# A change to a kernel

A Trainium2 kernel in raw Bass. Each change is traced through the code before it is run; then its result is given, and at the end why.

## The inputs

The reference program's inputs, by name, type and shape:

~~~text
x: float32 [8, 256, 256]
ctx_2048: float32 [8, 256, 512]
itok_Bx1_68_817: int32 [8, 1]
mask_BxS2_fk1: float32 [8, 256]
mask_BxS2_ik0: int32 [8, 256]
mask_BxS2_if0: int32 [8, 256]
L0_attn_wq_w: float32 [256, 256]
L0_attn_wk_w: float32 [256, 256]
L0_attn_wv_w: float32 [256, 256]
L0_attn_q_norm_w: float32 [256]
L0_attn_k_norm_w: float32 [256]
L0_attn_alpha_w: float32 [1, 16384]
L0_attn_theta_w: float32 [1, 16384]
L0_attn_eta_w: float32 [1, 16384]
L0_attn_mem_w0: float32 [512, 256]
L0_attn_mem_w1: float32 [256, 512]
L0_attn_mem_ln_w: float32 [256]
L0_xattn_W_src: float32 [512, 512]
L0_xattn_b_src: float32 [512]
L0_xattn_W_tgt: float32 [256, 256]
L0_xattn_b_tgt: float32 [256]
L0_xattn_W_out: float32 [256, 512]
L0_xattn_b_out: float32 [256]
L0_ffn_Wg: float32 [8, 256, 256]
L0_ffn_Wu: float32 [8, 256, 256]
L0_ffn_Wd: float32 [8, 256, 256]
L0_ffn_Wr: float32 [256, 8]
L0_ffn_temperature: float32 [1]
L1_attn_W_toP: float32 [256, 128]
L1_attn_W_U: float32 [256, 128, 4]
L1_attn_W_F: float32 [256, 128]
L1_attn_W_V: float32 [128, 4]
L1_attn_W_lam: float32 [128, 64]
L1_attn_B_mat: float32 [128, 64]
L1_attn_C_mat: float32 [64, 128]
L1_attn_W_fromP: float32 [128, 256]
L1_xattn_b: float32 [256]
L1_ffn_router_w: float32 [32, 256]
L1_ffn_router_bias: float32 [32]
L1_ffn_gate_w: float32 [32, 128, 256]
L1_ffn_up_w: float32 [32, 128, 256]
L1_ffn_down_w: float32 [32, 256, 128]
L1_ffn_sgate_w: float32 [512, 256]
L1_ffn_sup_w: float32 [512, 256]
L1_ffn_sdown_w: float32 [256, 512]
L2_attn_Wq: float32 [256, 256]
L2_attn_Wk: float32 [256, 256]
L2_attn_Wv: float32 [256, 256]
L2_attn_Wo: float32 [256, 256]
L2_attn_ln_w: float32 [256]
L2_attn_ln_b: float32 [256]
L2_xattn_b: float32 [1]
L2_ffn_w_gate: int32 [768, 256]
L2_ffn_w_up: int32 [768, 256]
L2_ffn_w_down: int32 [256, 768]
L3_attn_Wq: float32 [256, 256]
L3_attn_bq: float32 [256]
L3_attn_Wk: float32 [256, 256]
L3_attn_bk: float32 [256]
L3_attn_Wv: float32 [256, 256]
L3_attn_bv: float32 [256]
L3_attn_Wo: float32 [256, 256]
L3_attn_bo: float32 [256]
L3_attn_Wq_lsr: float32 [16, 16, 32]
L3_attn_Wk_lsr: float32 [16, 16, 32]
L3_xattn_W_in: float32 [256, 256]
L3_xattn_b_in: float32 [256]
L3_xattn_g_res: float32 [256]
L3_xattn_g_init: float32 [512]
L3_ffn_w1: float32 [256, 1024]
L3_ffn_b1: float32 [1024]
L3_ffn_w2: float32 [1024, 256]
L3_ffn_b2: float32 [256]
~~~

## The kernel

This version passes the check below. Parts that the changes do not touch are left out, as marked.

~~~python
import math
from contextlib import ExitStack
from itertools import chain
import numpy as np
import concourse.bass as bass
# ... lines 6 to 11 stand in the diff
P = 128
B, S, D = 8, 256, 256
N = B * S
NT = N // P
NG = 4
GT = N // NG
NEG = -1.0e30
PHASES = tuple(range(12))
MISC = [("ident", 128), ("ones", 128), ("half0", 128), ("half1", 128), ("tri", 128), ("iota", 256),
        ("pcol", 2), ("m16", 8), ("m32", 4), ("evo", 512), ("causal", 256), ("mhalf", 16), ("onesrow", 256)]
WCOLS = {
    0: [("wq", 512), ("wk", 512), ("wv", 512), ("gw", 768), ("qn", 256), ("kn", 256)],
    1: [("wsrc", 2048), ("wtgt", 512), ("wout", 1024), ("bk", 2), ("bt", 2), ("bv", 256), ("bo", 256)],
    2: [("wr", 16), ("temp", 1)],
    3: [("wp", 256), ("wu", 1024), ("wf", 256), ("wv", 4), ("wlam", 64), ("bm", 64), ("cm", 128), ("wfrom", 256)],
    4: [("b", 256)],
    5: [("rw", 64), ("rb", 32), ("sg", 1024), ("su", 1024), ("sd", 1024)],
# ... lines 29 to 31 left out
    9: [("wq", 512), ("wk", 512), ("wv", 512), ("wo", 512), ("bq", 2), ("bk", 2), ("bv", 256), ("bo", 256),
        ("lq", 256), ("lk", 256)],
    10: [("win", 512), ("bin", 256), ("gres", 256), ("ginit", 256), ("lt", 512)],
    11: [("w1", 2048), ("w2", 2048), ("b1", 8), ("b2", 256)],
}
STATE = [("w0T", 1024), ("w1", 1024), ("w1T", 1024), ("ln", 256)]
def total(cols):
    return sum(c for _, c in cols)
class Engine:
    def __init__(self, sem):
        self.sem, self.n, self.items, self.seen = sem, 0, [], {}
    def wait(self, *after):
        for t in after:
            if t is None:
                continue
            if isinstance(t, list):
# ... lines 48 to 50 left out
            if self.seen.get(sem.name, 0) < v:
                self.seen[sem.name] = v
                self.items.append((None, sem, v))
    def __call__(self, fn, *after, inc=True):
        self.wait(*after)
        if inc:
            self.n += 1
        self.items.append((fn, self.sem if inc else None, 1))
        return (self.sem, self.n) if inc else None
    def now(self):
        return (self.sem, self.n) if self.n else None
    def play(self, eng):
        for fn, sem, v in self.items:
            if fn is None:
                eng.wait_ge(sem, v)
            else:
                ins = fn(eng)
                if sem is not None:
# ... lines 69 to 72 left out
class Slot:
    def __init__(self, ap):
        self.ap, self.free, self.done = ap, None, None
class Ring:
    def __init__(self, aps):
        self.slots, self.i = [a if isinstance(a, Slot) else Slot(a) for a in aps], 0
    def take(self):
        s = self.slots[self.i % len(self.slots)]
        self.i += 1
        return s
def program(nc, a, out):
    with ExitStack() as ctx:
# ... lines 85 to 88 left out
        V, A, G, T, SP = (Engine(sem(n)) for n in ("s_dve", "s_act", "s_pool", "s_pe", "s_sp"))
        banks = [Slot(ctx.enter_context(nc.psum_tensor(f"ps{i}", [P, 512], F32))[:, :]) for i in range(8)]
        X = sb("X", NT * D)[:, :].rearrange("p (t d) -> p t d", d=D)
        XN = sb("XN", NT * D)[:, :].rearrange("p (t d) -> p t d", d=D)
        XT = sb("XT", 2 * N)[:, :].rearrange("p (k n) -> p k n", k=2)
# ... lines 94 to 96 left out
        SML = sb("SML", 1024)
        SCRN = 14848
        SCR = sb("SCR", SCRN)
# ... lines 100 to 105 left out
        C = carve(CST, MISC)
        ident, ones = C["ident"], C["ones"]
        def scratch(start=0):
            at = [start]
            def get(cols):
                at[0] += cols
                assert at[0] <= SCRN, at[0]
                return SCR[:, at[0] - cols:at[0]]
            return get
        f_x, f_c = [Flow(sem(f"f_x{g}")) for g in range(NG)], Flow(sem("f_c"))
# ... lines 116 to 119 left out
        def dma(flow, dst, src, *after):
            flow.n += 16
            SP.wait(*after)
            SP.items.append((lambda e: e.dma_start(dst, src), flow.sem, 16))
            return (flow.sem, flow.n)
        def mm(ps, lhsT, rhs, start, stop, *after, inc=False):
            return T(lambda e: e.matmul(ps, lhsT, rhs, start=start, stop=stop), *after, inc=inc)
        def group(ps, pairs, *after, inc=True):
            for i, (l, r) in enumerate(pairs):
                t = mm(ps, l, r, i == 0, i == len(pairs) - 1, *(after if i == 0 else ()),
                       inc=inc and i == len(pairs) - 1)
            return t
        def tr(ps, src, *after, inc=False):
            return T(lambda e: e.transpose(ps, src, ident), *after, inc=inc)
        def tt(q, o, i0, i1, op, *after):
            return q(lambda e: e.tensor_tensor(o, i0, i1, op), *after)
        def ts(q, o, i0, s1, s2, op0, op1, *after):
            if op1 is None:
                return q(lambda e: e.tensor_scalar(o, i0, s1, None, op0), *after)
            return q(lambda e: e.tensor_scalar(o, i0, s1, s2, op0, op1), *after)
        def stt(o, i0, s, i1, op0, op1, *after):
            return V(lambda e: e.scalar_tensor_tensor(o, i0, s, i1, op0, op1), *after)
# ... lines 142 to 144 left out
        def act(o, i, f, *after, bias=0.0, scale=1.0, acc=None):
            if acc is None:
                return A(lambda e: e.activation(o, i, f, bias=bias, scale=scale), *after)
            return A(lambda e: e.activation(o, i, f, bias=bias, scale=scale, accum_out=acc), *after)
        def cp(q, o, i, *after):
            if q is A:
                return A(lambda e: e.activation(o, i, ACT.Copy), *after)
            return q(lambda e: e.tensor_copy(o, i), *after)
        def red(o, i, op, *after, absolute=False):
            if absolute:
                return V(lambda e: e.tensor_reduce(o, i, AX.X, op, apply_absolute_value=True), *after)
            return V(lambda e: e.tensor_reduce(o, i, AX.X, op), *after)
# ... lines 157 to 189 left out
        sml = SML[:, 160:1024]
# ... lines 191 to 195 left out
        class Norm:
            def __init__(self, turn):
                self.tx, self.tn, self.turn, self.age, self.rs = [None] * NG, [None] * NT, turn, {}, {}
            def ready(self, g, *after):
                self.age[g] = 0
                self.rs[g] = stats(X, 4 * g, 1e-5, V.now(), *after)
            def scale(self, g):
# ... lines 203 to 220 left out
        class Store:
            def ready(self, g, *after):
                dma(f_o, out[:, 4 * g:4 * g + 4, :], X[:, 4 * g:4 * g + 4, :], *after)
            def scale(self, g):
                pass
            tick = lambda self: None
        ring_now, now, nxt = [None], [None], [None]
# ... lines 228 to 243 left out
        def turn_tiles(src, g, ring, *after):
            done = []
# ... lines 246 to 252 left out
        def tok(t):
            return slice(t * P, (t + 1) * P)
        def psum(*which):
            return Ring([banks[i] for i in which])
        def l0_attn(w, tw):
            R = psum(*range(8))
            tx, tn = begin(R)
# ... lines 260 to 265 left out
            w1 = st["w1"].rearrange("p (k n) -> p k n", k=2)
# ... lines 267 to 357 left out
            R, RG, RF = psum(6, 7), psum(0, 1, 2, 3, 4), psum(5)
            first = keys(0, RG)
# ... lines 360 to 406 left out
            for c in range(4):
# ... lines 408 to 491 left out
                b1, b0 = [], []
# ... lines 493 to 527 left out
                got = []
# ... lines 529 to 568 left out
            for g in range(NG):
# ... lines 570 to 580 left out
                pairs = []
# ... lines 582 to 605 left out
        def attend(get, nh, dk, dh, prep, q_of, k_of, v_of, mask_of, qscale, scale, post, causal=False):
            RS, RT, RO = psum(0, 1), psum(2, 3), psum(4, 5)
            QM = Ring([get(256) for _ in range(4)])
            SM = Ring([get(512).rearrange("p (q k) -> p q k", q=2) for _ in range(4)])
            PB = Ring([get(512).rearrange("p (q k) -> p q k", q=2) for _ in range(4)])
            PT = Ring([get(512).rearrange("p (k q) -> p k q", k=2) for _ in range(3)])
            MX = Ring([sml[:, 4 * i:4 * i + 4] for i in range(6)])
            RW = Ring([sml[:, 32 + 32 * i:32 + 32 * i + 2 * nh] for i in range(2)])
            RC = Ring([sml[:, 96 + 32 * i:96 + 32 * i + 2 * nh] for i in range(2)])
            items = [(b, h) for b in range(B) for h in range(nh)]
# ... lines 616 to 621 left out
            def finish(g):
                for _ in g:
                    pass
            def mask_q(b, h):
                if h == 0:
                    finish(preps[b])
                src, tq = q_of(b, h)
                d = QM.take()
                qm[(b, h)] = (d, ts(G, d.ap, src, hm[:, h % per:h % per + 1], qscale, ALU.mult, ALU.mult, d.free, tq))
            def scores(b, h):
# ... lines 632 to 636 left out
                for q in range(2):
                    t = mm(s.ap[:, q * 256:q * 256 + kn[q]], d.ap[:, tok(q)], kk[:, 0:kn[q]], True, True, s.free, tq, tk,
                           inc=q == 1)
                d.free = t
                m, sm, rw = MX.take(), SM.take(), rowsum[b]
                src = s.ap.rearrange("p (q k) -> p q k", q=2)
# ... lines 643 to 654 left out
            def turn(b, h):
# ... lines 656 to 658 left out
                last = [(k, q) for k in range(2) for q in range(2) if k * P < kn[q]]
                for k, q in last:
                    t = tr(r.ap[:, k * 256 + q * P:k * 256 + (q + 1) * P], pb.ap[:, q, tok(k)], r.free, u,
                           inc=(k, q) == last[-1])
# ... lines 663 to 671 left out
            def value(b, h):
# ... lines 673 to 679 left out
                first, end = h * dh % 32 == 0, (h + 1) * dh % 32 == 0
# ... lines 681 to 683 left out
                for i, (k, q0) in enumerate(steps):
                    t = mm(dst[:, q0:256], va[k], pt.ap[:, k, q0:256], first and i == 0, end and i == 1, o.free, u, tv,
                           inc=i == 1)
# ... lines 687 to 734 left out
        def project(OB, OT, R, fr):
            r = R.take()
            for k in range(2):
                for q in range(2):
                    t = tr(r.ap[:, k * 256 + q * P:k * 256 + (q + 1) * P], OB[:, q, tok(k)], r.free, fr["scaled"],
                           inc=k + q == 2)
# ... lines 741 to 744 left out
        def l0_xattn(w, tw):
            R = psum(6, 7)
            get = scratch()
            tx, tn = begin(R)
# ... lines 749 to 805 left out
            def post(b, o, rc, t, v):
# ... lines 807 to 814 left out
                ub = tt(G, xx, xx, rows(w["bo"], 2), ALU.add, tn[2 * b + 1], tw)
# ... lines 816 to 826 left out
        def ctx_attention(w, tw, nh):
            R = psum(6, 7)
            get = scratch()
            tx, tn = begin(R)
# ... lines 831 to 841 left out
            else:
                mi = get(2048).bitcast(I32)
                t_i = dma(f_d[0], mi, a["ik0_row"])
                u = cp(V, amask, mi, t_i)
                u = ts(V, amask, amask, -NEG, NEG, ALU.mult, ALU.add, u)
                t_am = ts(V, amask, amask, w["b"], None, ALU.add, None, u, tw)
            KB, VB = (by_two(get, 2, 512, 2) for _ in range(2))
            if nh == 16:
                VM = Ring([get(1024).rearrange("p (e k s) -> p e k s", e=2, k=2) for _ in range(2)])
            OB, OTs = (get(512).rearrange("p (k s) -> p k s", k=2) for _ in range(2))
# ... lines 852 to 859 left out
            dh = 256 // nh
            def prep(b):
                k, v, tl = ld[b]
                if nh == 16:
# ... lines 864 to 872 left out
            def q_of(b, h):
                return XT[:, h * dh // P, b * 256:(b + 1) * 256], tx[b // 2]
            def k_of(b, h):
                return cur[b][0].ap[:, h * dh // P, :], cur[b][2]
            def v_of(b, h):
                c = 32 * (h * dh // 32)
                v = cur[b][1].ap
                return [(v[:, h % 2, k, c:c + 32] if nh == 16 else v[:, k, c:c + 32]) for k in range(2)], cur[b][3]
            def post(b, o, rc, t, v):
                for s in cur[b][0:2]:
                    s.free = t
                if b + 2 < B:
                    load(b + 2)
                yield
                yield from unturn(o, rc, nh, OTs, OB, R, fr, t, v)
                xx = X[:, 2 * b:2 * b + 2, :]
                fr["ob"] = tt(G, xx, xx, OB, ALU.add, fr["scaled"], tn[2 * b + 1])
                ended.append((b, fr["ob"]))
                if nh == 8 and 8 in PHASES and 2 <= b:
# ... lines 892 to 898 stand in the diff
            SB = Ring([get(512) for _ in range(2)])
# ... lines 900 to 928 stand in the diff
                    for i in range(2):
                        t = group(r.ap[:, i * 256:(i + 1) * 256],
                                  [(hb.ap[:, m, (2 * h + i) * P:(2 * h + i + 1) * P], wd(m)) for m in range(nh)],
                                  r.free, th)
                    if col is None:
                        i0 = 4 * g + 2 * h
                        xx = X[:, i0:i0 + 2, :].rearrange("p t d -> p (t d)")
                        r.free = tt(V, xx, xx, r.ap, ALU.add, t, last_x[i0], last_x[i0 + 1])
                        last_x[i0] = last_x[i0 + 1] = r.free
                    else:
                        for i in range(2):
                            i0 = 4 * g + 2 * h + i
# ... lines 941 to 960 stand in the diff
            return dma(flow, RING[:, s0 * 768:(s0 + per) * 768], a[name][:, n, :], *after)
        l0e = {}
        def load_l0_experts(which, *after):
            if 2 in PHASES:
                for n in which:
                    l0e[n] = ring_expert("l0e", n, 2, *after)
        l1e = {}
        def load_l1_experts(*after):
            if 5 in PHASES:
                for n in range(16):
                    l1e[n] = ring_expert("l1e", n, 1, *after)
        def top_mask(vals, n, k, mask, *after):
            m8 = sml[:, 600:728].rearrange("p (t e) -> p t e", e=8)
# ... lines 974 to 982 left out
            return ts(V, mask, mask, -2.0, None, ALU.is_equal, None, u2)
        def l0_ffn(w, tw):
            R = psum(4, 5, 6, 7)
            get = scratch()
            tx, tn = begin(R)
            wr = w["wr"].rearrange("p (k n) -> p k n", k=2)
            it = sml[:, 0:1]
            z, inh, ds, zn, wt = (get(128) for _ in range(5))
            three = lambda x: x.rearrange("p (t e) -> p t e", e=8)
            fbp = get(16 * 14).rearrange("p (t e) -> p t e", e=14)
            msk = get(16 * 14).rearrange("p (t e) -> p t e", e=14)
            weight = []
            def route():
                u0 = V(lambda e: e.reciprocal(it, w["temp"]), tw)
                um = V(lambda e: e.memset(fbp[:, :, 8:14], -1.0))
                for g in range(NG):
                    tx[g]
                b = R.take()
                for t_ in range(NT):
                    t = group(b.ap[:, 8 * t_:8 * t_ + 8], [(XT[:, k, tok(t_)], wr[:, k, :]) for k in range(2)],
                              b.free, tx[t_ // 4], tw)
                b.free = u = ts(V, z, b.ap[:, 0:128], it, None, ALU.mult, None, t, u0)
                yield
                us = act(inh, z, ACT.Sigmoid, u)
                lo = 0.5 - math.log(4.0 / 3.0)
                u = ts(V, ds, inh, -1.0 / math.e, None, ALU.add, None, us)
                u = act(ds, ds, ACT.Abs, u)
                ue = act(wt, ds, ACT.Exp, u, scale=-1.0 / 0.1)
                uf = act(fbp[:, :, 0:8], three(ds), ACT.Exp, u, scale=-1.0 / 0.3)
                yield
                u = ts(V, zn, inh, float(np.float32(lo)), None, ALU.is_ge, None, us)
                u = stt(zn, inh, 0.5, zn, ALU.is_le, ALU.mult, u)
                uw = tt(V, wt, wt, zn, ALU.mult, u, ue)
                um = yield from top_mask(fbp, 8, 2, msk, uf, um)
                u = tt(V, three(ds), fbp[:, :, 0:8], msk[:, :, 0:8], ALU.mult, um)
                yield
                c1, c2, c3 = sml[:, 16:32], sml[:, 32:48], sml[:, 48:64]
                u = red(c1, three(ds), ALU.add, u)
                u = ts(V, c1, c1, 1e-8, None, ALU.max, None, u)
                u = V(lambda e: e.reciprocal(c1, c1), u)
                u = tt(V, three(ds), three(ds), bc(c1, 8), ALU.mult, u)
                u1 = red(c2, three(wt), ALU.add, uw)
                u1 = ts(V, c3, c2, 1e-8, None, ALU.is_lt, None, u1)
                yield
                u2 = ts(V, c2, c3, -1.0, 1.0, ALU.mult, ALU.add, u1)
                u = tt(V, three(ds), three(ds), bc(c3, 8), ALU.mult, u, u1)
                u2 = tt(V, three(wt), three(wt), bc(c2, 8), ALU.mult, u2)
                u = tt(V, wt, wt, ds, ALU.add, u, u2)
                yield
                u = red(c1, three(wt), ALU.add, u)
                u = ts(V, c1, c1, 1e-8, None, ALU.max, None, u)
# ... lines 1034 to 1047 stand in the diff
            tx, tn = begin(R)
            wp = w["wp"].rearrange("p (k n) -> p k n", k=2)
            wu = w["wu"].rearrange("p (k a n) -> p k a n", k=2, a=4)
            wf = w["wf"].rearrange("p (k n) -> p k n", k=2)
            tT, lam, ui, sT = get(2048), get(2048), get(2048), get(2048)
            FG = Ring([get(512) for _ in range(2)])
            TT = Ring([get(512) for _ in range(2)])
            cuts = [slice(g * GT, (g + 1) * GT) for g in range(NG)]
            tlam, tu = [], []
            for g in range(NG):
                xs = [XT[:, k, cuts[g]] for k in range(2)]
                b = R.take()
                t = group(b.ap, [(wp[:, k, :], xs[k]) for k in range(2)], b.free, tx[g], tw)
                b.free = u = cp(V, tT[:, cuts[g]], b.ap, t)
                for i in range(4):
                    b = R.take()
                    t = group(b.ap, [(wu[:, k, i, :], xs[k]) for k in range(2)], b.free)
                    b.free = u = stt(tT[:, cuts[g]], b.ap, w["wv"][:, i:i + 1], tT[:, cuts[g]], ALU.mult, ALU.add, t, u)
                b = R.take()
                t = group(b.ap, [(wf[:, k, :], xs[k]) for k in range(2)], b.free)
# ... lines 1068 to 1070 left out
                f.free = t = mm(b.ap[0:64, :], w["wlam"], f.ap, True, True, v, b.free, inc=True)
                b.free = v = act(lam[0:64, cuts[g]], b.ap[0:64, :], ACT.Sigmoid, t)
                b = R.take()
                t = mm(b.ap[0:64, :], w["bm"], tT[:, cuts[g]], True, True, u, b.free, inc=True)
                b.free = u2 = cp(A, ui[0:64, cuts[g]], b.ap[0:64, :], t)
# ... lines 1076 to 1080 left out
                t = mm(b.ap, w["cm"][0:64, :], sT[0:64, cuts[g]], True, True, us, b.free, inc=True)
                q = TT.take()
                b.free = u = tt(V, q.ap, tT[:, cuts[g]], b.ap, ALU.add, t, q.free)
                for h in range(2):
                    b = R.take()
                    for i in range(2):
                        t = mm(b.ap[:, i * 256:(i + 1) * 256], q.ap[:, tok(2 * h + i)], w["wfrom"], True, True, u,
                               b.free, inc=True)
                    xx = X[:, 4 * g + 2 * h:4 * g + 2 * h + 2, :].rearrange("p t d -> p (t d)")
                    b.free = u = tt(V, xx, xx, b.ap, ALU.add, t, tn[4 * g + 3])
# ... lines 1091 to 1093 left out
        def l1_ffn(w, tw):
            R = psum(4, 5, 6, 7)
            get = scratch()
            tx, tn = begin(R)
            rw = w["rw"].rearrange("p (k n) -> p k n", k=2)
            sc = get(16 * 36).rearrange("p (t e) -> p t e", e=36)
            msk = get(16 * 36).rearrange("p (t e) -> p t e", e=36)
            lg = get(512).rearrange("p (t e) -> p t e", e=32)
            c1 = sml[:, 16:32]
            weight = []
            def route():
                yield
                for g in range(NG):
                    tx[g]
                b = R.take()
                for t_ in range(NT):
                    t = group(b.ap[:, 32 * t_:32 * t_ + 32], [(XT[:, k, tok(t_)], rw[:, k, :]) for k in range(2)],
                              b.free, tx[t_ // 4], tw)
                um = V(lambda e: e.memset(sc[:, :, 32:36], -1.0))
                b.free = u = tt(V, lg, b.ap.rearrange("p (t e) -> p t e", e=32), rows(w["rb"], 16), ALU.add, t)
                u1 = red(c1, lg, ALU.max, u)
                yield
                u = tt(V, lg, lg, bc(c1, 32), ALU.subtract, u1)
                u = act(lg, lg, ACT.Exp, u)
                yield
                u1 = red(c1, lg, ALU.add, u)
                u1 = V(lambda e: e.reciprocal(c1, c1), u1)
                u = tt(V, sc[:, :, 0:32], lg, bc(c1, 32), ALU.mult, u1)
                um = yield from top_mask(sc, 32, 4, msk, u, um)
                u = tt(V, lg, sc[:, :, 0:32], msk[:, :, 0:32], ALU.mult, um)
                yield
                u = red(c1, lg, ALU.add, u)
                u = ts(V, c1, c1, 1e-12, None, ALU.max, None, u)
                u = V(lambda e: e.reciprocal(c1, c1), u)
                weight.append(tt(V, lg, lg, bc(c1, 32), ALU.mult, u))
# ... lines 1129 to 1149 stand in the diff
        def quantise(dst, src, nb, kind, work, *after):
            top, floor, bits = kind
            big, small = work
            am, s, r = (small.ap[:, i * nb:(i + 1) * nb] for i in range(3))
            y, m = (big.ap[:, i * 1024:i * 1024 + nb * 128].rearrange("p (b n) -> p b n", b=nb) for i in range(2))
            u = red(am, src, ALU.max, small.free, *after, absolute=True)
            u = ts(V, s, am, 1.0 / top, None, ALU.mult, None, u)
            u = V(lambda e: e.reciprocal(r, s), u)
            yield
            for i in range(nb):
                u1 = act(y[:, i, :], src[:, i, :], ACT.Copy, u, big.free, scale=r[:, i:i + 1])
            yield
            u = ts(V, m.bitcast(I32), y.bitcast(I32), 0x7F800000, None, ALU.bitwise_and, None, u1, big.free)
            u = ts(V, m, m, floor, 1.5 * 2.0 ** (23 - bits), ALU.max, ALU.mult, u)
            yield
            u = tt(G, y, y, m, ALU.add, u)
            u = tt(G, y, y, m, ALU.subtract, u)
            yield
            for i in range(nb):
                u1 = act(dst[:, i, :], y[:, i, :], ACT.Copy, u, scale=s[:, i:i + 1])
# ... lines 1170 to 1172 left out
        def quantise_weights(work):
            for n in ("wq", "wk", "wv", "wo"):
                w4 = W[6][n].rearrange("p (b n) -> p b n", n=128)
                w6[n] = yield from quantise(w4, w4, 4, E4, work, w_tok[6])
                yield
        def l2_attn(w, tw):
            R = RG = psum(*range(8))
            get = scratch()
            _, tn = begin(RG)
            sm = [Slot(sml[:, 24 * i:24 * i + 24]) for i in range(6)]
            work = [(Slot(get(2048) if i < 5 else RING[:, 10240:12288]), sm[i]) for i in range(6)]
            wT = RING[:, 8192:10240].rearrange("p (i k n) -> p i k n", i=4, k=2)
            sets = [Slot(x) for x in (RING[:, 0:4096], RING[:, 4096:8192], WA[1][:, 64:4160], get(4096))]
            if not w6:
                for _ in quantise_weights(work[0]):
                    pass
            tws, tx = [], {}
            for i, n in enumerate(("wq", "wk", "wv", "wo")):
                w3 = w[n].rearrange("p (o n) -> p o n", o=2)
                b = RG.take()
                for k in range(2):
                    for o in range(2):
                        t = tr(b.ap[:, k * 256 + o * P:k * 256 + (o + 1) * P], w3[:, o, tok(k)], b.free, w6[n],
                               inc=k + o == 2)
# ... lines 1197 to 1216 left out
            def batch(b_, i):
# ... lines 1218 to 1244 left out
                blk = parts["qk"].rearrange("p (b n) -> p b n", n=128)
# ... lines 1246 to 1248 left out
                for c in range(2):
                    b = R.take()
                    for k in range(2):
                        for q in range(2):
                            t = tr(b.ap[:, k * 256 + q * P:k * 256 + (q + 1) * P], QK[:, q, c, tok(k)], b.free, u,
                                   inc=k + q == 2)
# ... lines 1255 to 1271 left out
                for k in range(2):
                    for q in range(2):
                        t = tr(b.ap[:, k * 256 + q * P:k * 256 + (q + 1) * P], PB[:, q, tok(k)], b.free, u2,
                               inc=k + q == 2)
# ... lines 1276 to 1287 left out
                u = yield from quantise(ob, ob, 4, E4, wk, u)
                yield
                b = R.take()
                for k in range(2):
                    for q in range(2):
                        t = tr(b.ap[:, k * 256 + q * P:k * 256 + (q + 1) * P], OB[:, q, tok(k)], b.free, u,
                               inc=k + q == 2)
                b.free = u = cp(A, parts["ot"], b.ap, t, st.free)
                yield
                b = R.take()
                for q in range(2):
                    t = group(b.ap[:, q * 256:(q + 1) * 256], [(OT[:, k, tok(q)], wT[:, 3, k, :]) for k in range(2)],
# ... lines 1300 to 1307 left out
            while b_ < B or running:
                for chain in groups:
                    if chain and next(chain[0], "end") == "end":
                        chain.pop(0)
                for g in running[:]:
                    if next(g, "end") == "end":
                        running.remove(g)
                tick()
                if b_ < B and len(running) < 4 and b_ // 2 in tx:
                    running.append(batch(b_, b_ % 4))
                    b_ += 1
        l2w = {}
        def dequantise(n, parts):
            c = 4608 // parts
            l2w[0] = ts(G, RING[:, n * c:(n + 1) * c], W[8]["wi"].bitcast(I32)[:, n * c:(n + 1) * c],
                        float(np.float32(1.0 / 127.0)), None, ALU.mult, None, w_tok[8])
        def l2_ffn(w, tw):
            R = psum(*range(8))
            get = scratch()
            tx, tn = begin(R)
            if not l2w:
                dequantise(0, 1)
            wf = RING[:, 0:4608]
# ... lines 1331 to 1338 stand in the diff
            tx, tn = begin(R)
            w3 = {n: w[n].rearrange("p (k n) -> p k n", k=2) for n in ("wq", "wk", "wv", "wo")}
            lsr = {"wq": w["lq"].rearrange("p (k n) -> p k n", k=2), "wk": w["lk"].rearrange("p (k n) -> p k n", k=2)}
            F = by_two(get, 2, 512, 2)
            QB, KB = (Ring([RING[:, o + 1024 * i:o + 1024 * (i + 1)].rearrange("p (m s) -> p m s", m=4) for i in range(2)])
                      for o in (8192, 10240))
            VM = Ring([get(1024).rearrange("p (e k s) -> p e k s", e=2, k=2) for _ in range(2)])
            VB = by_two(get, 1, 512, 2)
            junk = Ring([get(512)])
            OB, OT, OTs = (get(512).rearrange("p (k s) -> p k s", k=2) for _ in range(3))
            evo = C["evo"].rearrange("p (e s) -> p e s", e=2)
            cur, fr = {}, {}
            def prep(b):
                tx[b // 2]
                sl = slice(b * 256, (b + 1) * 256)
                slots, tqk = [], []
                for n, bias, ring in (("wq", "bq", QB), ("wk", "bk", KB)):
                    f, dst = F.take(), ring.take()
                    r = R.take()
                    for m in range(2):
                        t = group(r.ap[:, m * 256:(m + 1) * 256], [(w3[n][:, k, tok(m)], XT[:, k, sl]) for k in range(2)],
                                  r.free, tx[b // 2], tw)
                    for m in range(2):
                        u = ts(V, f.ap[:, m, :], r.ap[:, m * 256:(m + 1) * 256], w[bias][:, m:m + 1], None, ALU.add,
# ... lines 1363 to 1365 left out
                    got = []
                    for hh in range(2):
                        r = R.take()
                        for i in range(2):
                            m = 2 * i + hh
                            o = 64 * hh
                            t = mm(r.ap[:, i * 256:(i + 1) * 256], lsr[n][o:o + 64, m // 2, :], f.ap[o:o + 64, m // 2, :],
                                   True, True, u, r.free, inc=True)
                        r.free = v = evac(dst.ap.rearrange("p (i e) s -> p e i s", e=2)[:, hh, :, :],
                                          r.ap.rearrange("p (i s) -> p i s", i=2), t, dst.free)
                        got.append(v)
                        yield
                    f.free = t
                    slots.append(dst)
                    tqk.append(got)
                vm, v = VM.take(), VB.take()
                r = R.take()
                for m in range(2):
                    t = group(r.ap[:, m * 256:(m + 1) * 256],
                              [(XT[:, i, tok(2 * b + m)], w3["wv"][:, i, :]) for i in range(2)], r.free)
# ... lines 1386 to 1396 left out
            def post(b, o, rc, t, v):
# ... lines 1398 to 1405 left out
                ub = tt(G, xx, xx, rows(w["bo"], 2), ALU.add, tn[2 * b + 1], tw)
# ... lines 1407 to 1428 left out
        def l3_xattn(w, tw):
# ... lines 1430 to 1433 left out
            tx, tn = begin(R)
# ... lines 1435 to 1460 left out
            tx, held = {}, {}
            def residual(g):
# ... lines 1463 to 1466 left out
                for i in range(4 * g, 4 * g + 4):
                    ub = tt(G, X[:, i, :], X[:, i, :], w["bin"], ALU.add, tn[i], tw)
# ... lines 1469 to 1473 left out
            def marks(b_):
# ... lines 1475 to 1483 left out
                oh.free = t = group(b.ap[:, 0:256], [(ones, oh.ap[:, h, :]) for h in range(2)], b.free, v)
                b.free = v = ts(V, cn.ap, b.ap[:, 0:256], 1.0, None, ALU.min, None, t, cn.free)
                cn.free = v = V(lambda e: e.tensor_tensor_scan(pl.ap, onesrow, cn.ap, -1.0, ALU.mult, ALU.add), v, pl.free)
                b = R.take()
                for h in range(2):
                    t = group(b.ap[:, h * 256:(h + 1) * 256],
                              [(lt[:, i, tok(h)], CX[:, 2 * b_ + i, 0:256]) for i in range(2)], b.free, uc, tw)
                b.free = v3 = cp(A, dp.ap.rearrange("p h d -> p (h d)"), b.ap, t, dp.free)
                v = ts(V, pl.ap, pl.ap, 0.0, 255.0, ALU.max, ALU.min, v)
                for h in range(2):
                    pl.free = v = ts(V, sel.ap[:, h, :], pl.ap, C["pcol"][:, h:h + 1], None, ALU.is_equal, None, v, sel.free)
                held[b_] = (sel, dp, v, v3)
            def add(b_):
                sel, dp, v, v3 = held.pop(b_)
                t_x, ub = tx[b_ // 2]
                b = R.take()
                for h in range(2):
                    t = group(b.ap[:, h * 256:(h + 1) * 256],
                              [(sel.ap[:, i, tok(h)], dp.ap[:, i, :]) for i in range(2)]
                              + [(XT[:, k, tok(2 * b_ + h)], win[:, k, :]) for k in range(2)], b.free, v, v3, t_x)
                sel.free = dp.free = t
                xx = X[:, 2 * b_:2 * b_ + 2, :].rearrange("p t d -> p (t d)")
                b.free = v = tt(V, xx, xx, b.ap, ALU.add, t, ub)
                if b_ % 2:
                    final(b_ // 2, v)
            rs = chain(*(residual(g) for g in range(NG)))
            ms = {b_: marks(b_) for b_ in range(B)}
            for s in range(2):
                next(ms[s])
                next(rs)
            for b_ in range(B):
                for _ in ms[b_]:
                    pass
                for _ in range(2):
                    next(rs, None)
                if b_ + 2 < B:
                    next(ms[b_ + 2])
                add(b_)
                tick()
        def l3_ffn(w, tw):
            R = psum(*range(8))
            get = scratch()
            tx, tn = begin(R)
            w1 = w["w1"].rearrange("p (k n) -> p k n", k=2)
# ... lines 1528 to 1535 stand in the diff
            q.wait(t_c)
        nhalf, onesrow = sml[:, 863:864], C["onesrow"]
        t_half = V(lambda e: e.memset(nhalf, 0.5))
        layers = [l0_attn, l0_xattn, l0_ffn, l1_attn, ctx_attention, l1_ffn, l2_attn, ctx_attention, l2_ffn, l3_attn,
                  l3_xattn, l3_ffn]
        load_weights(PHASES[0])
        nxt[0] = Norm(PHASES[0] not in (6, 10))
        ring_now[0] = psum(*range(8))
        for g in range(NG):
            nxt[0].ready(g, t_x[g])
            if g:
                nxt[0][g - 1]
        nxt[0].scale(NG - 1)
        barrier_tok[0] = t_x
        for n, p in enumerate(PHASES):
            t = barrier_tok[0]
            now[0] = nxt[0]
            nxt[0] = Norm(PHASES[n + 1] not in (6, 10)) if n + 1 < len(PHASES) else Store()
            if n + 1 < len(PHASES) and p != 0:
                load_weights(PHASES[n + 1], t)
# ... lines 1556 to 1561 left out
            if 10 in PHASES and (p == 9 or p == 10 and n == 0):
# ... lines 1563 to 1572 left out
        def _(e):
            SP.play(e)
        @block.vector
        def _(e):
            V.play(e)
        @block.scalar
        def _(e):
            A.play(e)
        @block.gpsimd
        def _(e):
            G.play(e)
        @block.tensor
        def _(e):
# ... lines 1586 to 1620 left out
def kernel(**inputs):
# ... lines 1622 to 1629 left out
    def col(v):
# ... lines 1631 to 1643 left out
    wu = i["L1_attn_W_U"].transpose(0, 2, 1).reshape(256, 512)
# ... lines 1645 to 1692 left out
    got = r.results[0]["out_0"]
    return np.ascontiguousarray(got.transpose(1, 0, 2)).reshape(B, S, D)
~~~

## The check

Each version is built for the chip and then run in the instruction-level simulator with its race detector on. The run must end, and the outputs must be finite and agree with the reference within bounds. A version can fail by a data race, a semaphore race, a deadlock, NaN or inf, wrong values, a read of memory that it has not written, or a refusal by the build. The simulator fills memory that was never written with NaN and refuses most reads of bytes that still belong to an earlier tile.

## Change 1, to the kernel above

~~~diff
--- before.py
+++ after.py
@@ -6,6 +6,7 @@
 from concourse import mybir
 F32 = mybir.dt.float32
 I32 = mybir.dt.int32
+F16 = mybir.dt.float16
 ALU = mybir.AluOpType
 ACT = mybir.ActivationFunctionType
 AX = mybir.AxisListType
@@ -892,7 +893,58 @@
                     dequantise(b - 2, 6)
             attend(get, nh, dh, dh, prep, q_of, k_of, v_of, lambda b, q: (am3[:, b, :], t_am), float(dh ** -0.5), 1.0,
                    post)
-        def units(items, weight, tx, get, nh, t0=None, relu=None, lag=1, hb=2, bg=None, last=False, start=None):
+        def plain(wg, wu):
+            def pairs(w):
+                return lambda m, g: [(w(k, m), XT[:, k, g * GT:(g + 1) * GT]) for k in range(2)]
+            return pairs(wg), wu and pairs(wu)
+        X16 = XN.rearrange("p t d -> p (t d)").bitcast(F16).rearrange("p (g j k n) -> p g j k n", g=NG, j=2, k=2)
+        x16 = {}
+        def split_tokens(g, tx):
+            t = tx[g]
+            src = XT[:, :, g * GT:(g + 1) * GT]
+            u = A(lambda e: e.activation(X16[:, g, 0, :, :], src, ACT.Copy, scale=1024.0), t)
+            x16[g] = stt(X16[:, g, 1, :, :], src, 1024.0, X16[:, g, 0, :, :], ALU.mult, ALU.subtract, u)
+        def split_weights(batch, R, sm):
+            nb = len(batch)
+            am, mx, dg, sc, pw = (sm.ap[:, 8 * i:8 * i + nb] for i in range(5))
+            bk = sm.ap[:, 40:40 + nb]
+            for i, it in enumerate(batch):
+                u = red(am[:, i:i + 1], it["src"], ALU.max, sm.free, it["loaded"](), absolute=True)
+                yield
+            b = R.take()
+            t = tr(b.ap[0:nb, 0:P], am, u, b.free, inc=True)
+            b.free = u = red(mx[0:nb, 0:1], b.ap[0:nb, 0:P], ALU.max, t)
+            u = ts(V, dg[0:nb, :], ident[0:nb, 0:nb], mx[0:nb, 0:1], None, ALU.mult, None, u)
+            b = R.take()
+            t = mm(b.ap[:, 0:nb], ones[0:nb, :], dg[0:nb, :], True, True, u, b.free, inc=True)
+            b.free = u = cp(V, pw, b.ap[:, 0:nb], t)
+            u = ts(V, pw.bitcast(I32), pw.bitcast(I32), 0x7F800000, None, ALU.bitwise_and, None, u)
+            u = ts(V, pw, pw, 2.0 ** -100, None, ALU.max, None, u)
+            v = ts(V, bk, pw, 2.0 ** -23, None, ALU.mult, None, u)
+            u = V(lambda e: e.reciprocal(sc, pw), u)
+            u = ts(V, sc, sc, 2.0 ** 13, None, ALU.mult, None, u)
+            yield
+            for i, it in enumerate(batch):
+                s = it["slot"]
+                hi, lo = s.ap
+                t = act(hi, it["src"], ACT.Copy, u, s.free, scale=sc[:, i:i + 1])
+                t = stt(lo, it["src"], sc[:, i:i + 1], hi, ALU.mult, ALU.subtract, t)
+                it["tok"].append([t, v])
+                it["back"] = bk[:, i:i + 1]
+                yield
+            sm.free = None
+        def halves(it, nh):
+            hi, lo = (a_.rearrange("p (w k n) -> p w k n", w=2, k=2) for a_ in it["slot"].ap)
+            def pairs(w):
+                def get(m, g):
+                    got = []
+                    for k in range(2):
+                        h, l = hi[:, w, k, tok(m)], lo[:, w, k, tok(m)]
+                        got += [(h, X16[:, g, 0, k, :]), (l, X16[:, g, 0, k, :]), (h, X16[:, g, 1, k, :])]
+                    return got
+                return get
+            return pairs(0), pairs(1)
+        def units(items, weight, tx, get, nh, t0=None, relu=None, lag=1, hb=2, bg=None, last=False, start=None, rush=None):
             RG, RU, RD = psum(0, 1), psum(2, 3), psum(4, 5, 6, 7)
             ring_now[0] = RD
             HB = Ring([get(512 * nh).rearrange("p (m n) -> p m n", m=nh) for _ in range(hb)])
@@ -900,29 +952,39 @@
             pend = {}
             last_x = start or [t0] * NT
             def up(n):
-                wg, wu, wd, tw, done, col = items[n // NG]
-                g = n % NG
+                it, g = items[n // NG], n % NG
+                if "need" in it:
+                    it["need"]()
+                back = it.get("back")
                 hb = HB.take()
                 th = []
                 for m in range(nh):
                     rg = RG.take()
-                    t = group(rg.ap, [(wg(k, m), XT[:, k, g * GT:(g + 1) * GT]) for k in range(2)], rg.free, tw, tx[g])
+                    t = group(rg.ap, it["gate"](m, g), rg.free, it["tok"], tx[g], x16[g] if back is not None else None)
                     if relu is not None:
                         rg.free = u = act(hb.ap[:, m, :], rg.ap, ACT.Relu, t, hb.free, bias=relu[:, m:m + 1])
                     else:
                         ru = RU.take()
-                        t2 = group(ru.ap, [(wu(k, m), XT[:, k, g * GT:(g + 1) * GT]) for k in range(2)], ru.free)
+                        t2 = group(ru.ap, it["up"](m, g), ru.free)
                         s = SB.take()
-                        rg.free = u = act(s.ap, rg.ap, ACT.Silu, t, s.free)
-                        s.free = ru.free = u = tt(V, hb.ap[:, m, :], s.ap, ru.ap, ALU.mult, u, t2, hb.free)
+                        rg.free = u = act(s.ap, rg.ap, ACT.Silu, t, s.free, scale=1.0 if back is None else back)
+                        if back is None:
+                            u = tt(V, hb.ap[:, m, :], s.ap, ru.ap, ALU.mult, u, t2, hb.free)
+                        else:
+                            u = stt(hb.ap[:, m, :], ru.ap, back, s.ap, ALU.mult, ALU.mult, u, t2, hb.free)
+                        s.free = ru.free = u
                     th.append(u)
                     tick()
                     if bg is not None:
                         next(bg, None)
+                if g == NG - 1:
+                    it["used"] = True
+                if g == NG - 1 and back is not None:
+                    it["slot"].free = [t2, u]
                 pend[n] = (hb, th)
             def down(n):
-                wg, wu, wd, tw, done, col = items[n // NG]
-                g = n % NG
+                it, g = items[n // NG], n % NG
+                wd, col = it["wd"], it.get("col")
                 hb, th = pend.pop(n)
                 for h in range(2):
                     r = RD.take()
@@ -941,20 +1003,33 @@
                             r.free = last_x[i0] = stt(X[:, i0, :], r.ap[:, i * 256:(i + 1) * 256], col[:, i0, :],
                                                       X[:, i0, :], ALU.mult, ALU.add, t, last_x[i0], weight)
                 hb.free = t
-                if g == NG - 1 and done is not None:
-                    done(t)
+                if g == NG - 1 and "done" in it:
+                    it["done"](t)
                 if last and n // NG == len(items) - 1:
                     final(g, last_x[4 * g:4 * g + 4])
             total_n = len(items) * NG
             for n in range(total_n + lag):
                 if n < total_n:
                     up(n)
-                if bg is not None and n == (total_n - 1 if weight is None or start else lag - 1):
+                if rush is not None and n == lag - 1:
+                    rush()
+                if n == total_n - 1 and bg is not None:
                     for _ in bg:
                         pass
                 if n >= lag:
                     down(n - lag)
             return last_x
+        def in_turn(*gens):
+            gens = list(gens)
+            while gens:
+                for g in gens[:]:
+                    if next(g, "end") == "end":
+                        gens.remove(g)
+                    yield
+        def finish(*gens):
+            for g in gens:
+                for _ in g:
+                    pass
         def ring_expert(name, n, per, *after):
             s0 = (n * per) % 16
             flow = f_r[s0]
@@ -1034,14 +1109,28 @@
                 u = V(lambda e: e.reciprocal(c1, c1), u)
                 weight.append(tt(V, three(wt), three(wt), bc(c1, 8), ALU.mult, u))
             items = []
+            slots = [Slot([get(512).bitcast(F16) for _ in range(2)]) for _ in range(4)]
             for n in range(8):
                 blk = RING[:, n * 1536:(n + 1) * 1536]
                 wg = blk[:, 0:512].rearrange("p (k n) -> p k n", k=2)
                 wu = blk[:, 512:1024].rearrange("p (k n) -> p k n", k=2)
                 wd = blk[:, 1024:1536].rearrange("p (k n) -> p k n", k=2)
-                items.append((lambda k, m, w_=wg: w_[:, k, tok(m)], lambda k, m, w_=wu: w_[:, k, tok(m)],
-                              lambda m, w_=wd: w_[:, m, :], l0e[n], None, three(wt)[:, :, n:n + 1]))
-            units(items, weight, tx, get, 2, t0=tn[-1], lag=5, hb=7, bg=route(), last=True)
+                ex = dict(wd=lambda m, w_=wd: w_[:, m, :], col=three(wt)[:, :, n:n + 1], tok=[l0e[n]])
+                if n < 2:
+                    ex["gate"], ex["up"] = plain(lambda k, m, w_=wg: w_[:, k, tok(m)], lambda k, m, w_=wu: w_[:, k, tok(m)])
+                else:
+                    ex.update(src=blk[:, 0:1024], loaded=lambda n=n: l0e[n], slot=slots[n % 4])
+                    ex["gate"], ex["up"] = halves(ex, 2)
+                items.append(ex)
+            first = route()
+            splits = []
+            for i in range(1, 4):
+                splits.append(split_weights(items[2 * i:2 * i + 2], R, Slot(sml[:, 80 + 48 * i:128 + 48 * i])))
+                for ex in items[2 * i:2 * i + 2]:
+                    ex["need"] = lambda i=i: finish(xs, *splits[0:i])
+            xs = (split_tokens(g, tx) for g in range(NG))
+            units(items, weight, tx, get, 2, t0=tn[-1], lag=5, hb=7, bg=chain(first, xs, *splits), last=True,
+                  rush=lambda: finish(first))
         def l1_attn(w, tw):
             R = psum(*range(8))
             get = scratch()
@@ -1129,21 +1218,51 @@
             sg = w["sg"].rearrange("p (k n) -> p k n", k=2)
             su = w["su"].rearrange("p (k n) -> p k n", k=2)
             sd = w["sd"].rearrange("p (k n) -> p k n", k=4)
-            start = units([(lambda k, m: sg[:, k, tok(m)], lambda k, m: su[:, k, tok(m)], lambda m: sd[:, m, :], tw, None,
-                            None)], None, tx, get, 4, t0=tn[-1], lag=2, hb=3, bg=route())
+            gate, upp = plain(lambda k, m: sg[:, k, tok(m)], lambda k, m: su[:, k, tok(m)])
+            slots = [Slot([get(256).bitcast(F16) for _ in range(2)]) for _ in range(4)]
+            hid = []
+            def kept(n):
+                hid.append(get(n))
+                return hid[-1]
             items = []
             for n in range(32):
                 blk = RING[:, (n % 16) * 768:(n % 16 + 1) * 768]
-                wg = blk[:, 0:256].rearrange("p (k n) -> p k n", k=2)
-                wu = blk[:, 256:512].rearrange("p (k n) -> p k n", k=2)
-                wd = blk[:, 512:768]
+                it = dict(wd=lambda m, w_=blk[:, 512:768]: w_, col=lg[:, :, n:n + 1], src=blk[:, 0:512], tok=[],
+                          loaded=lambda n=n: l1e[n])
                 def done(t, n=n):
                     if n < 16:
                         l1e[n + 16] = ring_expert("l1e", n + 16, 1, t)
-                        items[n + 16][3].append(l1e[n + 16])
-                items.append((lambda k, m, w_=wg: w_[:, k, :], lambda k, m, w_=wu: w_[:, k, :],
-                              lambda m, w_=wd: w_, [l1e[n]] if n < 16 else [], done, lg[:, :, n:n + 1]))
-            bg = quantise_weights((Slot(get(2048)), Slot(sml[:, 64:88]))) if 6 in PHASES else None
+                it["done"] = done
+                items.append(it)
+            def paced(i):
+                while any(n not in l1e for n in range(4 * i, 4 * i + 4)) or (i > 1 and "used" not in items[4 * i - 5]):
+                    yield
+                yield from split_weights(items[4 * i:4 * i + 4], R, Slot(sml[:, 96 + 48 * i:144 + 48 * i]))
+            splits = [paced(i) for i in range(8)]
+            def ready(upto):
+                for i in range(4):
+                    items[i]["slot"] = slots[i]
+                yield
+                for g in range(NG):
+                    split_tokens(g, tx)
+                    yield
+                yield from splits[0]
+            first = route()
+            start = units([dict(gate=gate, up=upp, wd=lambda m: sd[:, m, :], tok=[tw])], None, tx, kept, 4, t0=tn[-1], lag=1,
+                          hb=2, bg=chain(first, ready(0)))
+            free = [T.now(), V.now()]
+            for h in hid[0:2]:
+                for o in (0, 512):
+                    s = Slot([h[:, o + 256 * i:o + 256 * i + 256].bitcast(F16) for i in range(2)])
+                    s.free = free
+                    slots.append(s)
+            for n, it in enumerate(items):
+                it["slot"] = slots[n % 8]
+                it["gate"], it["up"] = halves(it, 1)
+                it["need"] = lambda n=n: finish(*splits[0:n // 4 + 1])
+            bg = chain(*splits[1:])
+            if 6 in PHASES:
+                bg = in_turn(bg, quantise_weights((Slot(get(2048)), Slot(sml[:, 64:88]))))
             units(items, weight, tx, get, 1, lag=2, hb=4, bg=bg, last=True, start=start)
         E4 = (448.0, 2.0 ** -6, 3)
         E5 = (57344.0, 2.0 ** -14, 2)
@@ -1331,8 +1450,8 @@
             wg = wf[:, 0:1536].rearrange("p (k n) -> p k n", k=2)
             wu = wf[:, 1536:3072].rearrange("p (k n) -> p k n", k=2)
             wd = wf[:, 3072:4608].rearrange("p (m n) -> p m n", m=6)
-            units([(lambda k, m: wg[:, k, tok(m)], lambda k, m: wu[:, k, tok(m)], lambda m: wd[:, m, :], l2w[0], None,
-                    None)], None, tx, get, 6, t0=tn[-1], last=True)
+            gate, upp = plain(lambda k, m: wg[:, k, tok(m)], lambda k, m: wu[:, k, tok(m)])
+            units([dict(gate=gate, up=upp, wd=lambda m: wd[:, m, :], tok=[l2w[0]])], None, tx, get, 6, t0=tn[-1], last=True)
         def l3_attn(w, tw):
             R = psum(6, 7)
             get = scratch()
@@ -1528,8 +1647,8 @@
             w2 = w["w2"].rearrange("p (m n) -> p m n", m=8)
             for g in range(NG):
                 ub = tt(G, X[:, 4 * g:4 * g + 4, :], X[:, 4 * g:4 * g + 4, :], rows(w["b2"], 4), ALU.add, tn[-1], tw)
-            units([(lambda k, m: w1[:, k, tok(m)], None, lambda m: w2[:, m, :], tw, None, None)], None, tx, get, 8, t0=ub,
-                  relu=w["b1"], last=True)
+            gate, _ = plain(lambda k, m: w1[:, k, tok(m)], None)
+            units([dict(gate=gate, wd=lambda m: w2[:, m, :], tok=[tw])], None, tx, get, 8, t0=ub, relu=w["b1"], last=True)
         t_x = [dma(f_x[g], X[:, 4 * g:4 * g + 4, :], a["x"][:, 4 * g:4 * g + 4, :]) for g in range(NG)]
         t_c = dma(f_c, CST[:, :], a["cst"])
         for q in (V, A, G, T):
~~~

### Trace

1. Hunks in order.
 - Import: `F16`.
 - Before `units`: `plain`; `X16`, an fp16 view of XN; `split_tokens` (A then V write X16); `split_weights` (V, PE, A; banks from R; `sm` columns 0..47; slot pairs hi/lo); `halves` (three fp16 products per k).
 - `up`: dict items, `need`, `back`, `used`, `slot.free`.
 - `down` and its loop: `done` through the dict, `rush`, bg drained at `total_n - 1`.
 - `in_turn`, `finish`: generator drivers.
 - `l0_ffn`: 4 slots in SCR, items 2..7 split, three splits.
 - `l1_ffn`: 4 slots plus 4 carved from `hid`, `paced` splits, start units with lag 1 and hb 2.
 - `l2_ffn`, `l3_ffn`: dict form only.

2. Shapes. XN has 16*256 = 4096 fp32 columns, hence 8192 fp16 = 4*2*2*512, so X16 fits. In l0 a half is 512 fp32 = 1024 fp16 = 2*2*256, against `src=blk[:, 0:1024]`. In l1 it is 256 fp32 = 512 fp16 = 2*2*128, against `blk[:, 0:512]`. All match.

3. Space. l0: 5*128 + 2*224 = 1088; slots 4*2*512 = 4096; HB 7*1024 = 7168; SB 1024; sum 13376 columns, below 14848 by 1472 columns (5888 bytes). l1: 576+576+512 = 1664; slots 2048; HB 4096; SB 1024; work 2048; HB 2048; SB 1024; sum 13952, below by 896 columns (3584 bytes): 55808 bytes against 59392. Both asserts hold. The `sml` ranges are 128..271 for l0 and 96..479 for l1, clear of `m8` at 600 and `c1` at 16.

4. Numbers. Weights are scaled by 2^13/pw, so they stay below 2^14; tokens are scaled by 2^10. `bk` is pw*2^-23, the inverse of both. Hi plus lo keep about 22 bits, and the omitted lo*lo product is tiny. The Trainium skill says VectorE computes in fp32 internally and PE accumulates in fp32 in PSUM, so fp16 operands are harmless there. The transpose `tr(b.ap[0:nb, 0:P], am, ...)` gives [nb,128] in fp32; `ones[0:nb, :]` with `dg` gives [128,nb]. Legal shapes, all starting at partition 0.

5. Does X16 overwrite XN while it is needed? `split_tokens` takes `tx[g]`, the token of the transposed group, before A writes group g. The next norm writes XN group g after `final(g, last_x...)`, whose V token follows the last item's down matmuls. MATMULs complete in program order, so the X16[g] reads by PE come before. The printed lines close this, as far as other users of XN can be seen.

6. l1 slot reuse. Split i writes slots (4i..4i+3)%8, last used by items 4i-8..4i-5. `"used" not in items[4 * i - 5]` holds it back until `up` of item 4i-5 at g=3, the same call that sets `it["slot"].free = [t2, u]`. For i=2 that is item 3, for i=7 item 23. Can `finish` spin for ever? Item 28 needs l1e[28..31], set by `done` of items 12..15, long before. For i=1 the new slots carry `free = [T.now(), V.now()]`. Ordered.

7. l1 ring reload. `done(t)` reloads blk n after the down matmul. A and V now also read `src`, but the gate matmul waits on `it["tok"]`, which holds the `stt` lo token, itself after A's hi. The reload is therefore ordered behind both.

8. l0 slot reuse. Items 2..7 take `slot=slots[n % 4]`: 2→2, 3→3, 4→0, 5→1, 6→2, 7→3. Thus items 7 and 3 share slot 3. Here the splits are bare `split_weights`, with no `paced` test. Does something else delay `splits[2]` until item 3 is finished?

9. Count `next(bg, None)`: nh=2, so two per `up`. `bg=chain(first, xs, *splits)`. `rush` at n=4 finishes `first`. n=5,6,7 make six calls: at least four `split_tokens` and two of `splits[0]`. If the hidden yields of `top_mask` leave `route` shorter, the chain is only further ahead. At n=8 `need` finishes `xs` and `splits[0]`. A two-item split has five yields: two reductions, one for the scale, two writes.
 - n=8, 9: calls 1-4 of `splits[1]` (items 4, 5).
 - n=10: call 5 writes item 5; call 6 starts `splits[2]` with its first reduction.
 - n=11: calls 7 and 8, second reduction and scale.
 - n=12, m=0: call 9 writes item 6 into slot 2.
 - n=12, m=1: call 10 writes item 7 into slot 3.

10. Slot 2: item 2 ran at n=8..11, and at n=11 (g=3) its `free` was set, so on this slowest schedule call 9 waits correctly. Slot 3: item 3 runs at n=12..15, and its `free` is set only at the end of n=15. At call 10 `s.free` is still None. `t = act(hi, it["src"], ACT.Copy, u, s.free, ...)` waits only for u, the V scale token.

11. Is that A write ordered with PE by accident? A's preceding Silu at n=12, m=1 waits for the gate group `t`, not for the up group `t2`, which also reads slot 3's hi and lo. The hi write and that up group have no edge between them. At n=13 the gate group waits for `it["tok"]` (item 3's own old tokens), `rg.free` (the Silu of n=12, m=0), `tx` and `x16[1]`; none is call 10's token. PE may read slot 3 while A and V rewrite it. Engines run in parallel and only semaphores order them, as the Trainium skill states in its architecture overview. Beyond the race, item 3 at g=1..3 would use item 7's weights with item 3's `back`.

12. Remaining places. `rush` finishes `first` before the first `down` at n=5, so `weight` is filled. The l0 lambdas bind `i=i`, and `xs` exists before `units` calls `need`. Split banks are taken and freed between yields. Every semaphore wait names an earlier issued token, so no cycle arises. l2 and l3 only change form.

13. Ranking. The builder's space and printed shapes look sound, and deadlock is excluded. The unguarded reuse of slot 3 in `l0_ffn` occurs on every schedule at n=12 or sooner. Wrong values would follow, but the race detector should meet the unordered accesses by A and PE first. The forecast is a data race in SBUF.

Verdict before the run: it fails with a data race (chance of passing: 4 in 100).

### Result

The version failed with a data race.

~~~text
RaceCondition: Single-core race (core 0)
WRITE(SCR) without proper synchronization with prior op READ(SCR) which is PE instruction #1751, but this WRITE is only synchronized with PE instructions through #1748.
Prior Instruction I-16019 :  PE Matmult out=[dt.float32@ps3_set:[[512, 128], [1, 512]]] in=[dt.float16@XN_set+1024:[[8192, 128], [1, 512]], dt.float16@SCR_set+8960:[[29696, 128], [1, 128]]] start_tensor_calc=False stop_tensor_calc=False tile_size=(128, 128) tile_position=(0, 0) 
Current Instruction I-9368 : ACT Activation out=[dt.float16@SCR_set+8320:[[29696, 128], [1, 1024]]] in=[dt.float32@RING_set+10752:[[12288, 128], [1, 1024]], 0, dt.float32@SML_set+409:[[1024, 128], [1, 1]], 0] func=ActivationFunctionType.Copy  update:S[s_act]++1
~~~

## Trying a fix

Step 11 found this. The ACT write at `SCR_set+8320` is slot 3's `hi`, fed by item 7's `RING_set+10752`. PE instruction #1751 still reads item 3's `wu` at 8960 (8320 + 512 + 128, m=1), while ACT is synchronized only through #1748.

~~~diff
--- before.py
+++ after.py
@@ -1124,7 +1124,11 @@
                 items.append(ex)
             first = route()
+            def paced(i):
+                while i > 2 and "used" not in items[2 * i - 3]:
+                    yield
+                yield from split_weights(items[2 * i:2 * i + 2], R, Slot(sml[:, 80 + 48 * i:128 + 48 * i]))
             splits = []
             for i in range(1, 4):
-                splits.append(split_weights(items[2 * i:2 * i + 2], R, Slot(sml[:, 80 + 48 * i:128 + 48 * i])))
+                splits.append(paced(i))
                 for ex in items[2 * i:2 * i + 2]:
                     ex["need"] = lambda i=i: finish(xs, *splits[0:i])
~~~

`splits[2]` now starts only after item 3's `up` at n=15, which also sets slot 3's `free`, so both writes wait for its last matmuls. Item 6 needs the split at n=24, so `finish` cannot spin for ever. Two more slots would need 2048 columns where 1472 remain. No space is added. The remaining risk is a second fault in `l1_ffn` or in left-out lines, which this early race would have hidden. Chance of passing: 85 in 100.

The patched version passed the check.

The pass confirms that holding the last split until item 3 is used removes the reported race, and that no second fault hid behind it in this check; the patched version was not run on a chip. The patch cures the fault: the `hi` write into the shared slot now waits for its recorded `free` token, and the `lo` write waits for the `hi` write. It gives up the early start of items 6 and 7's split and keeps the fp16 scheme whole. No other printed place needs the guard.

## Why change 1 failed

The deciding rule is in the code: a token reaches `Engine.wait` only if it is already recorded when the instruction is issued, and `None` is skipped. The Trainium skill's architecture page says engines run in parallel unless a semaphore joins them. Before the change each expert of `l0_ffn` was read straight from its own `RING` block, so no weight slot was reused. A chip would be harmed: g=1..3 of item 3 could read item 7's weights (not run).

The trace in hindsight. The forecast was right, for the real cause. Steps 8 to 11 decided it, and they hold. The message confirms n=12, m=1 exactly, which also settles that the last split stood where step 9 counted it, the doubt left by the omitted lines of `top_mask`. The space sums 13376 and 13952 recount correctly. The closure of step 5 covered only the users of XN that are printed. Step 6's `paced` test in `l1_ffn` is the same kind of guard that the patched version adds to `l0_ffn`.

To carry over. When a background generator fills reused slots whose `free` token is recorded by the consumer, count its steps against the consumer's last use. A token that is still None, or left from an earlier use, gives no wait for uses issued later, so hold the generator until the last use has recorded its token, order the write in another way, or fill a slot with no use outstanding.
